# A change to a kernel

A Trainium2 kernel in raw Bass. Each change is traced through the code before it is run; then its result is given, and at the end why.

## The inputs

From the reference program:

~~~python
kernel_name = 'mk_prb_d1_jaxref_r8_0d6f52'
_drawn_inputs = setup_inputs
def setup_inputs(seed: int=0):
    np.random.seed(seed)
    _w = jnp.asarray
    def _L0_attn_setup():
        import jax, jax.numpy as jnp
        import numpy as np
        DIM_IN, DIM_K, DIM_V, N_QUERY = (128, 128, 128, 8)
        def _kaiming_uniform(key, shape):
            fan_in = shape[-2] if len(shape) > 1 else shape[-1]
            gain = 1.0 / np.sqrt(3.0)
            bound = gain * np.sqrt(3.0 / fan_in)
            return jax.random.uniform(key, shape, jnp.float32, -bound, bound)
        key = jax.random.key(seed)
        kx, kq, kk, kv, ko = jax.random.split(key, 5)
        x = jax.random.normal(kx, (4, 256, DIM_IN), dtype=jnp.float32)
        proj_q = _kaiming_uniform(kq, (N_QUERY, DIM_IN, DIM_K))
        proj_k = _kaiming_uniform(kk, (DIM_IN, DIM_K))
        proj_v = _kaiming_uniform(kv, (DIM_IN, DIM_V))
        proj_o = _kaiming_uniform(ko, (N_QUERY, DIM_IN, DIM_V))
        return {'x': x, 'proj_q': proj_q, 'proj_k': proj_k, 'proj_v': proj_v, 'proj_o': proj_o}
    _L0_attn_in = _L0_attn_setup()
    def _L0_ffn_setup():
        import jax, jax.numpy as jnp
        import numpy as np
        A, M, H = (4, 128, 128)
        E, N = (8, 512)
        key = jax.random.key(seed)
        kx, k1, k2 = jax.random.split(key, 3)
        x = jax.random.normal(kx, (A, M, H), dtype=jnp.float32)
        w1 = jax.random.normal(k1, (E, H, N), dtype=jnp.float32) * 0.02
        w2 = jax.random.normal(k2, (E, N, H), dtype=jnp.float32) * 0.02
        return {'x': x, 'w1': w1, 'w2': w2}
    _L0_ffn_in = _L0_ffn_setup()
    _d = {'L0_attn_x': _L0_attn_in['x'], 'L0_attn_proj_q': _L0_attn_in['proj_q'], 'L0_attn_proj_k': _L0_attn_in['proj_k'], 'L0_attn_proj_v': _L0_attn_in['proj_v'], 'L0_attn_proj_o': _L0_attn_in['proj_o'], 'L0_ffn_w1': _L0_ffn_in['w1'], 'L0_ffn_w2': _L0_ffn_in['w2']}
    _x0 = _d['L0_attn_x']
    _d['L0_attn_x'] = jax.random.normal(jax.random.fold_in(jax.random.key(seed), 1), (8, 1024, 128), dtype=_x0.dtype)
    del _x0
    return _d
def setup_inputs(seed=0):
    import zlib
    import numpy as np
    out = dict(_drawn_inputs(seed))
    spreads = {}
    factors = {}
    for name, (base, spread) in spreads.items():
        noise = np.random.default_rng([zlib.crc32(name.encode()), seed]).standard_normal(out[name].shape)
        drawn = base * np.exp(spread * noise) if base else spread * noise
        out[name] = jnp.asarray(drawn.astype(out[name].dtype))
    for name, factor in factors.items():
        out[name] = (out[name] * factor).astype(out[name].dtype)
    return out
~~~

## The kernel

This version passes the check below. Parts that the changes do not touch are left out, as marked.

~~~python
import math
import concourse.bass as bass
from concourse import mybir
from contextlib import ExitStack
F32, F16, U32 = mybir.dt.float32, mybir.dt.float16, mybir.dt.uint32
ALU = mybir.AluOpType
ACT = mybir.ActivationFunctionType
AX_X, AX_XY = mybir.AxisListType.X, mybir.AxisListType.XY
P = 128
EPS = 1e-5
TINY = 2.0 ** -100
EXPONENT = 0x7F800000
LOG_BOOST = math.log(16.0)
def attention_ffn(nc, x, wq, wk, wv, wo, w1, w2, out):
    B, N, D = x.shape
    H = wq.shape[0]
    E, _, M = w1.shape
    assert D == P and N == 1024 and H == 8 and M == 512
    NT = N // P
    HT = NT // 2
    TILES = B * NT
    PAIRS = B * H
    BLOCKS = 2 * PAIRS
    UNITS = 4 * BLOCKS
    PERIODS = UNITS + 9
    MC = M // P
    YW = P + 2
    BANK = 512
    SB = 6
    PR = 4
    RING = 12
    KEEP = 3 * NT
    AHEAD = NT + 2
    FIRST_TILES = ((0, HT), (HT, HT), (NT, AHEAD - NT))
# ... lines 35 to 37 left out
    with ctx:
        def sb(name, shape, dt):
            return ctx.enter_context(nc.sbuf_tensor(name, shape, dt))
        def pb(name, shape, dt=F32):
            return ctx.enter_context(nc.psum_tensor(name, shape, dt))
        def sem(name):
            return ctx.enter_context(nc.semaphore(name))
# ... lines 45 to 51 left out
        var_eps = sb("var_eps", [P, AHEAD + 2], F32)
        rstd = sb("rstd", [P, AHEAD + 2], F32)
        minus_half = sb("minus_half", [P, AHEAD], F32)
        a_hi = sb("a_hi", [P, H, P], F16)
        a_lo = sb("a_lo", [P, H, P], F16)
        c_hi = sb("c_hi", [P, H, YW], F16)
        c_lo = sb("c_lo", [P, H, YW], F16)
        c32 = sb("c32", [P, H * P], F32)
        f32w = sb("f32w", [P, D], F32)
        f_hi = sb("f_hi", [P, D], F16)
        f_lo = sb("f_lo", [P, D], F16)
        amax = sb("amax", [P, 3], F32)
        amax_one = sb("amax_one", [1, 3], F32)
        ones_row = sb("ones_row", [1, P], F32)
        amax_floor = sb("amax_floor", [P, 3], F32)
        scale = sb("scale", [P, 3], F32)
        inv_scale = sb("inv_scale", [P, 3], F32)
        ident = sb("ident", [P, P], F32)
        ident16 = sb("ident16", [P, P], F16)
        centre = sb("centre", [P, P], F32)
        g_hi = sb("g_hi", [P, 2, BANK], F16)
        g_lo = sb("g_lo", [P, 2, BANK], F16)
        key_max = sb("key_max", [P, 2, P], F16)
        minus_max = sb("minus_max", [P, 2, P], F16)
# ... lines 76 to 87 left out
        wkvT = sb("wkvT", [P, 2 * P], F32)
# ... lines 89 to 93 left out
        woT = pr32[:, 3, :]
        s_ps = pb("s_ps", [P, SB * BANK])
        t_ps = pb("t_ps", [P, 2 * BANK])
        q_in, o_in, kv_in = sem("q_in"), sem("o_in"), sem("kv_in")
        x_in = [sem("x_in%d" % n) for n in range(5)]
        w1_in, w2_in = sem("w1_in"), sem("w2_in")
        consts, slot_set = sem("consts"), sem("slot_set")
        transposed, evacuated, kv_ready, folded, c_copied = (
            sem(n) for n in ("transposed", "evacuated", "kv_ready", "folded", "c_copied"))
        wq_first_ready = sem("wq_first_ready")
        amax_ready, amax_rowed, amax_found, amax_spread, scales_a, scales, hi_ready, weights_ready = (
            sem(n) for n in ("amax_ready", "amax_rowed", "amax_found", "amax_spread", "scales_a", "scales", "hi_ready",
                             "weights_ready"))
        ln_stats, ln_mean, ln_var, ln_rstd, ln_xn32, ln_hi, xn_ready = (
            sem(n) for n in ("ln_stats", "ln_mean", "ln_var", "ln_rstd", "ln_xn32", "ln_hi", "xn_ready"))
        xT_ps, xT_ready = sem("xT_ps"), sem("xT_ready")
        g_ps, g_hi_ready, g_lo_ready = sem("g_ps"), sem("g_hi_ready"), sem("g_lo_ready")
        high_done, keys_max, turned, max_found, rowed, bias_ready = (
            sem(n) for n in ("high_done", "keys_max", "turned", "max_found", "rowed", "bias_ready"))
# ... lines 113 to 121 left out
        def x_hi(tile, count=1):
            return xT[:, 0, (tile % KEEP) * P:(tile % KEEP + count) * P]
        def x_lo(tile, count=1):
            return xT[:, 1, (tile % KEEP) * P:(tile % KEEP + count) * P]
        def batch_tile(k):
            return (k // (2 * H)) * NT
        def query_tile(k):
            return batch_tile(k) + (k % 2) * HT
        def head(k):
            return (k // 2) % H
        def bank(u, half):
            at = (2 * u + half) % SB
            return s_ps[:, at * BANK:(at + 1) * BANK]
        def both_banks(u):
            at = (2 * u) % SB
            return s_ps[:, at * BANK:(at + 2) * BANK]
        a_ps = s_ps[:, 4 * BANK:6 * BANK]
        def c_ps(half):
            return s_ps[:, (2 + half) * BANK:(3 + half) * BANK]
        def first_turned(first):
            return (t_ps[:, BANK:2 * BANK] if first == 0 else s_ps[:, 3 * BANK:4 * BANK]).bitcast(F16)
        def summing(n):
            return (n + 1) // 4 - 2
        def sum_bank(k):
            return t_ps[:, (k % 2) * BANK:(k % 2 + 1) * BANK]
        W1_BANK, FOLD_BANK = 0, 1
        FOLDS = {4: 0, 5: 1}
        def turn_bank(n):
            return sum_bank(FOLD_BANK) if n < 4 else sum_bank(summing(n) + 1)
        def maxima_turned(u):
            if u % 4 == 2:
                return bank(u + 1, 1)[:, 0:P // 2].bitcast(F16)
            return turn_bank(u)[:, 0:P // 2].bitcast(F16)
        def maxima_row(u):
            return turn_bank(u + 1)[:, 2 * P:3 * P]
        def ffn_tile(n):
            pair, at = divmod(n, 8)
            late = pair - (PAIRS - NT)
            if at == 4:
                tile = pair - 2 if late < 0 else PAIRS - NT - 1 + 2 * late
            elif at == 0 and late >= 0:
                tile = PAIRS - NT - 2 + 2 * late
            else:
                return None
            return tile if 0 <= tile < TILES else None
        def turn_tile(n):
            pair, at = divmod(n, 8)
            if n == 4:
                return NT
            return pair + NT if at == 0 and pair >= 1 and pair + NT < TILES else None
        def ln_slot(tile):
            return AHEAD + tile % 2
        def ln_tile(pair):
            return pair + AHEAD if 0 <= pair and pair + AHEAD < TILES else None
        def projected(k):
            return bank(4 * (k - 1) + 2, 1) if k >= 1 else sum_bank(0)
        def head_part(k, g):
            return bank(4 * k + 12 + g, 1)
        SPREAD = {5: 1, 9: 2}
        def amax_row(n):
            return bank(0, 0)[0:1, 0:P] if n is None else bank(n + 1, 0)[0:1, 0:P]
        def amax_spread_ps(n):
            return bank(0, 1)[:, 0:1] if n is None else bank(n + 2, 0)[:, 0:1]
        def ffn_part(n):
            return bank(n + 1, 0)[:, 0:D]
        F_CENTRED = 7
        def turned_part(n):
            return bank(n + 1, 0)[:, 0:P].bitcast(F16)
        @block.sync
        def _(sp):
            sp.dma_start(wkv[:, 0, :], wk).then_inc(kv_in, 16)
            sp.dma_start(wkv[:, 1, :], wv).then_inc(kv_in, 16)
            sp.dma_start(xacc[:, 0:HT, :], x_tiles[:, 0:HT, :]).then_inc(x_in[0], 16)
            sp.dma_start(xacc[:, HT:NT, :], x_tiles[:, HT:NT, :]).then_inc(x_in[1], 16)
            sp.dma_start(wo_sb, wo.rearrange("h d v -> d h v")).then_inc(o_in, 16)
            sp.dma_start(xacc[:, NT:AHEAD, :], x_tiles[:, NT:AHEAD, :]).then_inc(x_in[2], 16)
            sp.dma_start(w1_sb[:, :, :], w1.rearrange("e h n -> h e n")).then_inc(w1_in, 16)
            sp.dma_start(xacc[:, AHEAD:2 * NT, :], x_tiles[:, AHEAD:2 * NT, :]).then_inc(x_in[3], 16)
            sp.dma_start(w2_sb[:, :, :, :], w2.rearrange("e (c p) d -> p e c d", p=P)).then_inc(w2_in, 16)
            sp.dma_start(xacc[:, 2 * NT:TILES, :], x_tiles[:, 2 * NT:TILES, :]).then_inc(x_in[4], 16)
            for b in range(B):
                for half in range(2):
                    k = 2 * (b * H + H - 1) + half
                    first = query_tile(k)
                    sp.wait_ge(ffn_added, first + HT)
                    sp.wait_ge(y_added, 2 * k + 2)
                    sp.dma_start(out_tiles[:, first:first + HT, :], xacc[:, first:first + HT, :]).then_inc(stored, 16)
            sp.wait_ge(stored, 16 * 2 * B)
        @block.gpsimd
        def _(pool):
            pool.memset(ident[:, :], 0.0).then_inc(consts, 1)
            pool.memset(minus_half[:, :], -0.5).then_inc(consts, 1)
            pool.wait_ge(consts, 1)
            pool.affine_select(out=ident[:, :], in_=ident[:, :], compare_op=ALU.not_equal, fill=1.0,
                               base=0, pattern=[[-1, P]], channel_multiplier=1).then_inc(consts, 1)
            pool.wait_ge(consts, 3)
            pool.tensor_copy(centre[:, :], ident[:, :]).then_inc(consts, 1)
            pool.wait_ge(consts, 5)
            pool.memset(centre[0:1, :], -1.0).then_inc(consts, 1)
            pool.wait_ge(consts, 6)
            pool.memset(centre[0:1, 0:1], 0.0).then_inc(consts, 1)
            def first_rstd(g):
                first, count = FIRST_TILES[g]
                pool.wait_ge(ln_var, g + 1)
                pool.tensor_tensor(rstd[:, first:first + count], var_eps[:, first:first + count],
                                   minus_half[:, 0:count], ALU.pow).then_inc(ln_rstd, count)
            def xn_low(tile, row, tiles):
                pool.wait_ge(ln_hi, tile + tiles)
                if tile:
                    pool.wait_ge(xn_ready, tile)
                at = tile % KEEP
                pool.tensor_tensor(xn_lo[:, at:at + tiles, 1:D], xn32[:, row:row + tiles, 1:D],
                                   xn_hi[:, at:at + tiles, 1:D], ALU.subtract).then_inc(xn_ready, tiles)
            first_rstd(0)
            first_rstd(1)
            xn_low(0, 0, HT)
            xn_low(HT, HT, HT)
            first_rstd(2)
            def normalise_next(tile):
                pool.wait_ge(ln_rstd, tile + 1)
                pool.wait_ge(ln_hi, tile)
                pool.wait_ge(xn_ready, tile)
                slot = ln_slot(tile)
                pool.tensor_scalar(xn32[:, 0, 1:D], xacc[:, tile, 1:D], mean_var[:, slot, 0:1],
                                   rstd[:, slot:slot + 1], ALU.subtract, ALU.mult).then_inc(ln_xn32, 1)
            def p_low(u):
                pool.wait_ge(p_hi_ready, u + 1)
                pool.tensor_tensor(pr_lo[:, u % RING, :], pr32[:, u % PR, :], pr_hi[:, u % RING, :], ALU.subtract)\
                    .then_inc(p_lo_ready, 1)
            def add_head(k, g, ffn_adds):
                tile = query_tile(k) + 2 * g
                acc = xacc[:, tile:tile + 2, :]
                if ffn_adds >= 1:
                    pool.wait_ge(ffn_added, ffn_adds)
                if k >= 1 or g >= 1:
                    pool.wait_ge(y_added, 2 * k + g)
                pool.wait_ge(y_scaled, 2 * k + g + 1)
                pool.tensor_tensor(acc, acc, y_tmp[:, g, :, :], ALU.add).then_inc(y_added, 1)
            def add_ffn(tile, head_adds):
                acc = xacc[:, tile, :]
                pool.wait_ge(y_added, head_adds)
                pool.wait_ge(ffn_scaled, tile + 1)
                pool.tensor_tensor(acc, acc, ffn_tmp[:, :], ALU.add).then_inc(ffn_added, 1)
            head_adds = ffn_adds = 0
            for n in range(PERIODS + 1):
                k, at = divmod(n, 4)
                if n == 2:
                    xn_low(NT, NT, AHEAD - NT)
                if 1 <= n < UNITS:
                    p_low(n - 1)
                if at == 0 and 0 <= k - 3 < BLOCKS:
                    add_head(k - 3, 0, ffn_adds)
                    head_adds += 1
                if (tile := ffn_tile(n)) is not None:
                    add_ffn(tile, head_adds)
                    ffn_adds += 1
# ... lines 278 to 280 left out
                if (tile := ln_tile(n // 8 - 1)) is not None:
                    if n % 8 == 0:
                        slot = ln_slot(tile)
                        pool.wait_ge(ln_var, tile - AHEAD + len(FIRST_TILES) + 1)
                        pool.tensor_tensor(rstd[:, slot:slot + 1], var_eps[:, slot:slot + 1], minus_half[:, 0:1], ALU.pow)\
                            .then_inc(ln_rstd, 1)
                    if n % 8 == 1:
                        normalise_next(tile)
                    if n % 8 == 4:
                        xn_low(tile, 0, 1)
        @block.scalar
        def _(act):
            act.dma_start(wq_sb, wq.rearrange("h d k -> d h k")).then_inc(q_in, 16)
            act.wait_ge(consts, 3)
            act.activation(ident16[:, :], ident[:, :], ACT.Copy).then_inc(consts, 1)
            def split_high(tile, row, tiles):
                act.wait_ge(ln_xn32, tile + tiles)
                if tile > NT:
                    act.wait_ge(ln_hi, tile)
                at = tile % KEEP
                act.activation(xn_hi[:, at:at + tiles, 1:D], xn32[:, row:row + tiles, 1:D], ACT.Copy)\
                   .then_inc(ln_hi, tiles)
            def empty_w1(e):
                act.wait_ge(w1_turned, e + 1)
                act.activation(w1T[:, e, :], sum_bank(W1_BANK), ACT.Copy).then_inc(w1_evacuated, 1)
            def high_of_a(first, count):
                heads = a_ps.rearrange("p (h k) -> p h k", h=H)[:, first:first + count, :]
                act.activation(a_hi[:, first:first + count, :], heads, ACT.Copy, scale=inv_scale[:, 0:1])\
                   .then_inc(hi_ready, 1)
            def empty_c(half):
                act.wait_ge(folded, half + 2)
                act.activation(c32[:, half * BANK:(half + 1) * BANK], c_ps(half), ACT.Copy).then_inc(c_copied, 1)
            split_high(0, 0, HT)
            split_high(HT, HT, HT)
            act.wait_ge(transposed, 3)
            act.activation(woT, s_ps[:, N:2 * N], ACT.Copy).then_inc(evacuated, 1)
            act.wait_ge(scales, 1)
            high_of_a(0, 1)
            def g_high(k):
                act.wait_ge(g_ps, k + 1)
                act.activation(g_hi[:, k % 2, :], projected(k), ACT.Copy).then_inc(g_hi_ready, 1)
            def exponentials(u):
                act.wait_ge(scores_ready, u + 1)
                if u >= PR:
                    act.wait_ge(p_lo_ready, u - PR + 1)
                act.activation(pr32[:, u % PR, :], both_banks(u), ACT.Exp, bias=boost[:, 0:1], scale=scale[:, 0:1])\
                   .then_inc(exp_done, 1)
            def p_high(u):
                act.wait_ge(exp_done, u + 1)
                if u >= RING:
                    act.wait_ge(pv_done, (u - RING) // 4 + 1)
                act.activation(pr_hi[:, u % RING, :], pr32[:, u % PR, :], ACT.Copy).then_inc(p_hi_ready, 1)
            def t_high(k):
                act.wait_ge(pv_done, k + 1)
                if k >= 1:
                    act.wait_ge(y_ps, 2 * k)
                act.activation(t_hi[:, :], sum_bank(k), ACT.Copy).then_inc(t_hi_ready, 1)
            g_high(0)
            empty_c(0)
            high_of_a(1, H - 1)
            empty_c(1)
            for n in range(PERIODS):
# ... lines 343 to 357 left out
                if n == 7:
                    act.wait_ge(scales, 2)
                    act.activation(c_hi[:, :, 0:P], c32[:, :].rearrange("p (h k) -> p h k", h=H), ACT.Copy,
                                   scale=inv_scale[:, 1:2]).then_inc(hi_ready, 1)
        @block.tensor
        def _(pe):
            def three_pass(dst, lhs_hi, lhs_lo, rhs_hi, rhs_lo, start=True, stop=True):
                pe.matmul(dst, lhs_hi, rhs_hi, start=start, stop=False)
                pe.matmul(dst, lhs_hi, rhs_lo, start=False, stop=False)
                return pe.matmul(dst, lhs_lo, rhs_hi, start=False, stop=stop)
            def keep_going(count):
                for n in range(count):
                    pe.matmul(sum_bank(0).rearrange("p (n c) -> p n c", c=P), ident16[:, :],
                              ident16[:, :].unsqueeze(1).to_broadcast([P, 4, P]), start=True, stop=True)
            pe.wait_ge(consts, 7)
            keep_going(6)
            pe.wait_ge(kv_in, 32)
            for n in range(2):
                last = pe.matmul(t_ps[:, n * P:(n + 1) * P], wkv[:, n, :], centre[:, :], start=True, stop=True)
            last.then_inc(transposed, 1)
            pe.wait_ge(q_in, 16)
            for h in range(H):
                last = pe.transpose(s_ps[:, h * P:(h + 1) * P], wq_sb[:, h, :], ident[:, :])
            last.then_inc(transposed, 1)
            pe.wait_ge(kv_ready, 1)
            keep_going(5)
            pe.wait_ge(evacuated, 1)
            for h in range(H):
                last = pe.matmul(a_ps[:, h * P:(h + 1) * P], wqT[:, h, :], wkvT[:, 0:P], start=True, stop=True)
            last.then_inc(folded, 1)
            pe.wait_ge(o_in, 16)
            for h in range(H):
                last = pe.transpose(s_ps[:, N + h * P:N + (h + 1) * P], wo_sb[:, h, :], ident[:, :])
            last.then_inc(transposed, 1)
            def fold_c(half):
                pe.wait_ge(evacuated, 2)
                if half == 1:
                    pe.wait_ge(xT_ready, NT)
                pe.matmul(c_ps(half), wkvT[:, P:2 * P], woT[:, half * BANK:(half + 1) * BANK], start=True, stop=True)\
                  .then_inc(folded, 1)
            def turn_tiles(first):
                pe.wait_ge(xn_ready, first + HT)
                if first:
                    pe.wait_ge(evacuated, 2)
                for t in range(first, first + HT):
                    at = (t - first) * 2 * P
                    pe.transpose(first_turned(first)[:, at:at + P], xn_hi[:, t, :], ident16[:, :])
                    last = pe.transpose(first_turned(first)[:, at + P:at + 2 * P], xn_lo[:, t, :], ident16[:, :])
                last.then_inc(xT_ps, 1)
            def row_of_amax(weight, n):
                pe.wait_ge(amax_ready, weight + 1)
                pe.matmul(amax_row(n), amax[:, weight:weight + 1], ident[:, :], start=True, stop=True)\
                  .then_inc(amax_rowed, 1)
            def spread_amax(weight, n):
                pe.wait_ge(amax_found, weight + 1)
                pe.matmul(amax_spread_ps(n), ones_row[0:1, :], amax_one[0:1, weight:weight + 1], start=True, stop=True)\
                  .then_inc(amax_spread, 1)
            def turn_w1(e):
                if e == 0:
                    pe.wait_ge(w1_in, 16)
                    pe.wait_ge(g_lo_ready, 1)
                else:
                    pe.wait_ge(w1_evacuated, e)
                for c in range(MC):
                    last = pe.transpose(sum_bank(W1_BANK)[:, c * P:(c + 1) * P], w1_sb[:, e, c * P:(c + 1) * P], ident[:, :])
                last.then_inc(w1_turned, 1)
            def project(k):
                tile = query_tile(k)
                pe.wait_ge(xT_ready, tile + HT)
                three_pass(projected(k), a_hi[:, head(k), :], a_lo[:, head(k), :], x_hi(tile, HT), x_lo(tile, HT))\
                    .then_inc(g_ps, 1)
            def high_pass(u, half):
                k, j = divmod(u, 4)
                if half == 0:
                    if j == 0:
                        pe.wait_ge(g_hi_ready, k + 1)
                        pe.wait_ge(xT_ready, batch_tile(k) + NT)
                    if (tile := ffn_tile(u - 1)) is not None:
                        pe.wait_ge(ffn_scaled, tile + 1)
# ... lines 437 to 464 left out
                if half == 1:
                    last.then_inc(high_done, 1)
            def low_passes(u):
                k, j = divmod(u, 4)
                pe.wait_ge(bias_ready, u + 1)
                if j == 0:
                    pe.wait_ge(g_lo_ready, k + 1)
                for t in range(NT):
                    dst = bank(u, t // HT)[:, (t % HT) * P:(t % HT + 1) * P]
                    pe.matmul(dst, x_hi(batch_tile(k) + t), g_lo[:, k % 2, j * P:(j + 1) * P],
                              start=False, stop=False, skip_group_check=True)
                    last = pe.matmul(dst, x_lo(batch_tile(k) + t), g_hi[:, k % 2, j * P:(j + 1) * P],
                                     start=False, stop=True, skip_group_check=True)
                last.then_inc(scores_ready, 1)
            def turn_keys_max(u):
                pe.wait_ge(keys_max, u + 1)
                if u >= 1:
                    pe.wait_ge(bias_ready, u)
                if u == 7:
                    pe.wait_ge(f_copied, 1)
                if u == 4:
                    pe.wait_ge(w1_evacuated, E)
                pe.transpose(maxima_turned(u), key_max[:, u % 2, :], ident16[:, :]).then_inc(turned, 1)
            def max_to_row(u):
                pe.wait_ge(max_found, u + 1)
                if u == 3:
                    pe.wait_ge(w1_evacuated, E)
                if u % 4 == 2 and summing(u) >= 0:
                    pe.wait_ge(t_lo_ready, summing(u) + 1)
                pe.matmul(maxima_row(u), minus_max[:, u % 2, :], ident16[:, :], start=True, stop=True)\
                  .then_inc(rowed, 1)
# ... lines 496 to 514 left out
            def fold_ffn(e):
                if e == 0:
                    pe.wait_ge(w2_in, 16)
                    pe.wait_ge(w1_evacuated, E)
                    pe.wait_ge(max_found, 4)
                    pe.wait_ge(bias_ready, 3)
                for c in range(MC):
                    last = pe.matmul(sum_bank(FOLD_BANK)[:, 0:D], w1T[:, e, c * P:(c + 1) * P], w2_sb[:, e, c, :],
                                     start=e == 0 and c == 0, stop=e == E - 1 and c == MC - 1)
                if e == E - 1:
                    last.then_inc(f_ps, 1)
            def chunk(n, place, first=True, rest=True):
                if n < 4 and rest:
                    turn_w1(2 * n + place)
                if n in FOLDS and rest:
                    for e in range(2):
                        fold_ffn(4 * FOLDS[n] + 2 * place + e)
                k, t = summing(n), 2 * ((n + 1) % 4) + 1 + place
                if t == NT:
                    k, t = k + 1, 0
                if 0 <= k < BLOCKS:
                    weigh(k, t, first, rest)
            def head_out(k, g):
                c_h, c_l = c_hi[:, head(k), :], c_lo[:, head(k), :]
                dst = head_part(k, g)
                for q in range(2):
                    cols = slice((2 * g + q) * P, (2 * g + q + 1) * P)
                    last = three_pass(dst[:, q * 256:q * 256 + YW], t_hi[:, cols], t_lo[:, cols], c_h, c_l)
                last.then_inc(y_ps, 1)
            def small_products(n):
                k, at = divmod(n, 4)
                if 2 <= n <= UNITS + 1:
                    pe.wait_ge(exp_done, n - 1)
                if n == 1:
                    pe.wait_ge(weights_ready, 2)
                if n == F_CENTRED:
                    pe.wait_ge(f_copied, 1)
                    pe.matmul(ffn_part(n), centre[:, :], f32w[:, :], start=True, stop=True).then_inc(f_ps, 1)
                if n in SPREAD:
                    row_of_amax(SPREAD[n], n)
                if n - 1 in SPREAD:
                    spread_amax(SPREAD[n - 1], n - 1)
                if at == 1 and k + 1 < BLOCKS:
                    project(k + 1)
                if at == 3 and 0 <= k - 2 < BLOCKS:
                    if k == 2:
                        pe.wait_ge(weights_ready, 3)
                    pe.wait_ge(t_lo_ready, k - 1)
                    if k >= 3:
                        pe.wait_ge(y_scaled, 2 * (k - 2))
                    head_out(k - 2, 0)
                if (tile := ffn_tile(n)) is not None:
                    pe.wait_ge(weights_ready, 4)
                    three_pass(ffn_part(n), x_hi(tile), x_lo(tile), f_hi[:, :], f_lo[:, :]).then_inc(ffn_ps, 1)
                if (tile := turn_tile(n)) is not None:
                    pe.wait_ge(xn_ready, tile + 1)
                    pe.transpose(turned_part(n)[:, 0:P], xn_hi[:, tile % KEEP, :], ident16[:, :])
                    pe.transpose(turned_part(n)[:, P:2 * P], xn_lo[:, tile % KEEP, :], ident16[:, :]).then_inc(xT_ps, 1)
                if at == 0 and 0 <= k - 3 < BLOCKS:
                    head_out(k - 3, 1)
            keep_going(8)
            row_of_amax(0, None)
            turn_tiles(0)
            spread_amax(0, None)
            keep_going(5)
            pe.wait_ge(weights_ready, 1)
            project(0)
            turn_tiles(HT)
            fold_c(0)
            for n in range(PERIODS):
                at = n % 4
                if n < UNITS:
                    high_pass(n, 0)
                if 1 <= n <= UNITS and at != 3:
                    max_to_row(n - 1)
                if n < UNITS:
                    high_pass(n, 1)
                if 1 <= n <= UNITS and at == 3:
                    max_to_row(n - 1)
                if n == 0:
                    fold_c(1)
                chunk(n, 0)
                small_products(n)
                if 1 <= n <= UNITS:
                    low_passes(n - 1)
                if at == 2:
                    chunk(n, 1, rest=False)
# ... lines 602 to 605 left out
        def _(dve):
            dve.memset(xn_hi[:, :, 0:1], 1.0).then_inc(slot_set, 1)
            dve.memset(xn_lo[:, :, 0:1], 0.0).then_inc(slot_set, 1)
            dve.memset(boost[:, :], LOG_BOOST).then_inc(slot_set, 1)
            dve.memset(c_hi[:, :, P:YW], 0.0).then_inc(slot_set, 1)
            dve.memset(c_lo[:, :, P:YW], 0.0).then_inc(slot_set, 1)
            dve.memset(minus_max[:, :, :], 0.0).then_inc(slot_set, 1)
            dve.wait_ge(slot_set, 6)
            dve.memset(c_hi[0:1, :, P:P + 1], 1.0).then_inc(slot_set, 1)
            dve.memset(ones_row[:, :], 1.0).then_inc(slot_set, 1)
            dve.wait_ge(slot_set, 8)
            def tile_mean(slot):
                dve.bn_aggr(mean_var[:, slot, :], stats[:, slot, :]).then_inc(ln_mean, 1)
            def normalise(tile, slot, row):
                dve.tensor_scalar(xn32[:, row, 1:D], xacc[:, tile, 1:D], mean_var[:, slot, 0:1],
                                  rstd[:, slot:slot + 1], ALU.subtract, ALU.mult).then_inc(ln_xn32, 1)
            def split_high(tile, row, tiles):
                dve.wait_ge(ln_xn32, tile + tiles)
                dve.wait_ge(ln_hi, tile)
                at = tile % KEEP
                dve.tensor_copy(xn_hi[:, at:at + tiles, 1:D], xn32[:, row:row + tiles, 1:D]).then_inc(ln_hi, tiles)
            def find_amax(n, source):
                dve.tensor_reduce(amax[:, n:n + 1], source, AX_X, ALU.max, apply_absolute_value=True)\
                   .then_inc(amax_ready, 1)
            def reduce_amax(weight, n):
                dve.wait_ge(amax_rowed, weight + 1)
                dve.tensor_reduce(amax_one[0:1, weight:weight + 1], amax_row(n), AX_X, ALU.max).then_inc(amax_found, 1)
            def power_of_two(weight, n):
                dve.wait_ge(amax_spread, weight + 1)
                dve.tensor_scalar_max(amax_floor[:, weight:weight + 1], amax_spread_ps(n), TINY).then_inc(scales_a, 1)
                dve.wait_ge(scales_a, 2 * weight + 1)
                dve.tensor_scalar(scale[:, weight:weight + 1].bitcast(U32), amax_floor[:, weight:weight + 1].bitcast(U32),
                                  EXPONENT, None, ALU.bitwise_and).then_inc(scales_a, 1)
                dve.wait_ge(scales_a, 2 * weight + 2)
                dve.reciprocal(inv_scale[:, weight:weight + 1], scale[:, weight:weight + 1]).then_inc(scales, 1)
                dve.wait_ge(scales, weight + 1)
            def low_of_a(first, count):
                heads = a_ps.rearrange("p (h k) -> p h k", h=H)[:, first:first + count, :]
                dve.wait_ge(hi_ready, 1 if first == 0 else 2)
                dve.scalar_tensor_tensor(out=a_lo[:, first:first + count, :], in0=heads, scalar=inv_scale[:, 0:1],
                                         in1=a_hi[:, first:first + count, :], op0=ALU.mult, op1=ALU.subtract)\
                   .then_inc(weights_ready, 1)
            dve.wait_ge(transposed, 1)
            dve.tensor_copy(wkvT[:, :], t_ps[:, 0:2 * P]).then_inc(kv_ready, 1)
            def tile_stats(g):
                first, count = FIRST_TILES[g]
                dve.wait_ge(x_in[g], 16)
                for t in range(first, first + count):
                    dve.bn_stats(stats[:, t, :], xacc[:, t, :]).then_inc(ln_stats, 1)
            def tile_means(g):
                first, count = FIRST_TILES[g]
                for t in range(first, first + count):
                    dve.wait_ge(ln_stats, t + 1)
                    tile_mean(t)
                dve.wait_ge(ln_mean, first + count)
                dve.tensor_scalar_add(var_eps[:, first:first + count], mean_var[:, first:first + count, 1], EPS)\
                   .then_inc(ln_var, 1)
            def normalise_first(g, begin=0, end=HT):
                first, count = FIRST_TILES[g]
                dve.wait_ge(ln_rstd, first + count)
                for t in range(first + begin, first + min(end, count)):
                    normalise(t, t, t)
            def copy_first(first):
                dve.wait_ge(xT_ps, first // HT + 1)
                dve.tensor_copy(xT[:, :, first * P:(first + HT) * P].rearrange("p k (t c) -> p k t c", c=P),
                                first_turned(first).rearrange("p (t k c) -> p k t c", k=2, c=P)).then_inc(xT_ready, HT)
            tile_stats(0)
            wq_turned = s_ps[:, 0:N].rearrange("p (h d) -> p h d", h=H)
            dve.wait_ge(transposed, 2)
            dve.tensor_copy(wq_first[:, :], wq_turned[:, :, 0]).then_inc(wq_first_ready, 1)
            dve.wait_ge(wq_first_ready, 1)
            dve.tensor_tensor(wqT, wq_turned, wq_first[:, :].unsqueeze(2).to_broadcast([P, H, P]), ALU.subtract)\
               .then_inc(evacuated, 1)
            tile_means(0)
            tile_stats(1)
            tile_means(1)
            normalise_first(0)
            dve.wait_ge(folded, 1)
            find_amax(0, a_ps)
            normalise_first(1, 0, 2)
            reduce_amax(0, None)
            normalise_first(1, 2, 4)
            power_of_two(0, None)
            copy_first(0)
            low_of_a(0, 1)
            tile_stats(2)
            tile_means(2)
            copy_first(HT)
            def g_low(k):
                dve.wait_ge(g_hi_ready, k + 1)
                dve.tensor_tensor(g_lo[:, k % 2, :], projected(k), g_hi[:, k % 2, :], ALU.subtract).then_inc(g_lo_ready, 1)
            def max_of_keys(u):
                dve.wait_ge(high_done, u + 1)
                dve.tensor_reduce(key_max[:, u % 2, :], both_banks(u).rearrange("p (t q) -> p q t", q=P),
                                  AX_X, ALU.max).then_inc(keys_max, 1)
            def find_max(u):
                dve.wait_ge(turned, u + 1)
                dve.tensor_reduce(minus_max[:, u % 2, 0:1], maxima_turned(u), AX_X, ALU.max, negate=True)\
                   .then_inc(max_found, 1)
            def place_bias(u):
                k, j = divmod(u, 4)
                dve.wait_ge(rowed, u + 1)
                if j == 0:
                    dve.wait_ge(g_lo_ready, k + 1)
                dve.tensor_copy(g_lo[0:1, k % 2, j * P:(j + 1) * P], maxima_row(u)[0:1, :]).then_inc(bias_ready, 1)
            def p_low_last():
                u = UNITS - 1
                dve.wait_ge(p_hi_ready, u + 1)
                dve.tensor_tensor(pr_lo[:, u % RING, :], pr32[:, u % PR, :], pr_hi[:, u % RING, :], ALU.subtract)\
                   .then_inc(p_lo_ready, 1)
            def t_low(k):
                dve.wait_ge(t_hi_ready, k + 1)
                dve.tensor_tensor(t_lo[:, :], sum_bank(k), t_hi[:, :], ALU.subtract).then_inc(t_lo_ready, 1)
            def scale_head(k, g):
                count = 2 * k + g + 1
                y = head_part(k, g).rearrange("p (q c) -> p q c", c=256)
                dve.wait_ge(y_ps, count)
                dve.reciprocal(recip[:, g, :], y[:, :, P]).then_inc(y_recip, 1)
                if count > 2:
                    dve.wait_ge(y_added, count - 2)
                dve.wait_ge(y_recip, count)
                dve.scalar_tensor_tensor(out=y_tmp[:, g, :, :], in0=y[:, :, 0:D], scalar=scale[:, 1:2],
                                         in1=recip[:, g, :].unsqueeze(2).to_broadcast([P, 2, D]),
                                         op0=ALU.mult, op1=ALU.mult).then_inc(y_scaled, 1)
            def scale_ffn(n, tile):
                dve.wait_ge(ffn_ps, tile + 1)
                if tile >= 1:
                    dve.wait_ge(ffn_added, tile)
                dve.tensor_scalar(ffn_tmp[:, :], ffn_part(n), scale[:, 2:3], None, ALU.mult).then_inc(ffn_scaled, 1)
            def copy_turned(n, tile):
                at = (tile % KEEP) * P
                dve.wait_ge(xT_ps, tile - NT + 3)
                dve.tensor_copy(xT[:, :, at:at + P], turned_part(n)[:, 0:2 * P].rearrange("p (k c) -> p k c", k=2))\
                   .then_inc(xT_ready, 1)
            def between_maxima(n):
# ... lines 741 to 763 left out
                    dve.wait_ge(f_ps, 2)
                    dve.tensor_copy(f32w[:, :], ffn_part(n)).then_inc(f_copied, 1)
                if n == 10:
                    dve.tensor_scalar(f_hi[:, :], f32w[:, :], inv_scale[:, 2:3], None, ALU.mult).then_inc(hi_ready, 1)
            def before_bias(n):
                pair, at = divmod(n, 8)
                if at == 0 and (tile := ln_tile(pair)) is not None:
                    if pair == 0:
                        dve.wait_ge(x_in[3], 16)
                    if tile == 2 * NT:
                        dve.wait_ge(x_in[4], 16)
                    dve.bn_stats(stats[:, ln_slot(tile), :], xacc[:, tile, :]).then_inc(ln_stats, 1)
                if at == 1 and (tile := ln_tile(pair)) is not None:
                    dve.wait_ge(ln_stats, tile + 1)
                    dve.wait_ge(ln_xn32, tile - 1)
                    tile_mean(ln_slot(tile))
                if at == 3 and (tile := ln_tile(pair)) is not None:
                    dve.wait_ge(ln_mean, tile + 1)
                    slot = ln_slot(tile)
                    dve.tensor_scalar_add(var_eps[:, slot:slot + 1], mean_var[:, slot, 1:2], EPS).then_inc(ln_var, 1)
                if n < 4:
                    dve.wait_ge(w1_turned, 2 * n + 2)
                    dve.tensor_copy(w1T[:, 2 * n + 1, :], sum_bank(W1_BANK)).then_inc(w1_evacuated, 1)
                if n == 0:
                    normalise_first(2)
                if n == 1:
                    split_high(NT, NT, AHEAD - NT)
                if n == 4:
                    dve.wait_ge(c_copied, 2)
                    find_amax(1, c32[:, :])
                if n == 8:
                    dve.wait_ge(f_copied, 2)
                    find_amax(2, f32w[:, :])
                if n == 8:
                    dve.wait_ge(hi_ready, 3)
                    dve.scalar_tensor_tensor(out=c_lo[:, :, 0:P], in0=c32[:, :].rearrange("p (h k) -> p h k", h=H),
                                             scalar=inv_scale[:, 1:2], in1=c_hi[:, :, 0:P],
                                             op0=ALU.mult, op1=ALU.subtract).then_inc(weights_ready, 1)
                if n == 11:
                    dve.wait_ge(hi_ready, 4)
                    dve.scalar_tensor_tensor(out=f_lo[:, :], in0=f32w[:, :], scalar=inv_scale[:, 2:3], in1=f_hi[:, :],
                                             op0=ALU.mult, op1=ALU.subtract).then_inc(weights_ready, 1)
# ... lines 806 to 818 left out
            dve.wait_ge(y_scaled, 2 * BLOCKS)
            dve.wait_ge(ffn_added, TILES)
            dve.wait_ge(y_added, 2 * BLOCKS - 4)
            dve.tensor_tensor(xacc[:, last:last + 2, :], xacc[:, last:last + 2, :], y_tmp[:, 1, :, :], ALU.add)\
               .then_inc(y_added, 1)
_INS = ['L0_attn_x', 'L0_attn_proj_q', 'L0_attn_proj_k', 'L0_attn_proj_v', 'L0_attn_proj_o', 'L0_ffn_w1', 'L0_ffn_w2']
def kernel(**inputs):
# ... lines 826 to 831 left out
    for name in _INS:
        a = _np.ascontiguousarray(inputs[name])
        arrays[f"in_{name}_dram"] = a
        args.append(nc.dram_tensor(f"in_{name}_dram", a.shape, _mybir.dt.from_np(a.dtype), kind="ExternalInput").ap())
    shape = inputs['L0_attn_x'].shape
    args.append(nc.dram_tensor("out_0_dram", shape, _mybir.dt.float32, kind="ExternalOutput").ap())
# ... lines 838 to 841 left out
~~~

## The check

Each version is built for the chip and then run in the instruction-level simulator with its race detector on. The run must end, and the outputs must be finite and agree with the reference within bounds. A version can fail by a data race, a semaphore race, a deadlock, NaN or inf, wrong values, a read of memory that it has not written, or a refusal by the build. The simulator fills memory that was never written with NaN and refuses most reads of bytes that still belong to an earlier tile.

## Change 1, to the kernel above

~~~diff
--- before.py
+++ after.py
@@ -60,7 +60,7 @@
         f32w = sb("f32w", [P, D], F32)
         f_hi = sb("f_hi", [P, D], F16)
         f_lo = sb("f_lo", [P, D], F16)
-        amax = sb("amax", [P, 3], F32)
+        amax = sb("amax", [P, 4], F32)
         amax_one = sb("amax_one", [1, 3], F32)
         ones_row = sb("ones_row", [1, P], F32)
         amax_floor = sb("amax_floor", [P, 3], F32)
@@ -97,7 +97,7 @@
         q_in, o_in, kv_in = sem("q_in"), sem("o_in"), sem("kv_in")
         x_in = [sem("x_in%d" % n) for n in range(5)]
         w1_in, w2_in = sem("w1_in"), sem("w2_in")
-        consts, slot_set = sem("consts"), sem("slot_set")
+        consts, rounded, slot_set = sem("consts"), sem("rounded"), sem("slot_set")
         transposed, evacuated, kv_ready, folded, c_copied = (
             sem(n) for n in ("transposed", "evacuated", "kv_ready", "folded", "c_copied"))
         wq_first_ready = sem("wq_first_ready")
@@ -166,7 +166,7 @@
             return tile if 0 <= tile < TILES else None
         def turn_tile(n):
             pair, at = divmod(n, 8)
-            if n == 4:
+            if n == 12:
                 return NT
             return pair + NT if at == 0 and pair >= 1 and pair + NT < TILES else None
         def ln_slot(tile):
@@ -179,7 +179,7 @@
             return bank(4 * k + 12 + g, 1)
         SPREAD = {5: 1, 9: 2}
         def amax_row(n):
-            return bank(0, 0)[0:1, 0:P] if n is None else bank(n + 1, 0)[0:1, 0:P]
+            return bank(0, 0)[0:1, 0:2 * P] if n is None else bank(n + 1, 0)[0:1, 0:P]
         def amax_spread_ps(n):
             return bank(0, 1)[:, 0:1] if n is None else bank(n + 2, 0)[:, 0:1]
         def ffn_part(n):
@@ -216,9 +216,9 @@
                                base=0, pattern=[[-1, P]], channel_multiplier=1).then_inc(consts, 1)
             pool.wait_ge(consts, 3)
             pool.tensor_copy(centre[:, :], ident[:, :]).then_inc(consts, 1)
+            pool.wait_ge(consts, 4)
+            pool.memset(centre[0:1, :], -1.0).then_inc(consts, 1)
             pool.wait_ge(consts, 5)
-            pool.memset(centre[0:1, :], -1.0).then_inc(consts, 1)
-            pool.wait_ge(consts, 6)
             pool.memset(centre[0:1, 0:1], 0.0).then_inc(consts, 1)
             def first_rstd(g):
                 first, count = FIRST_TILES[g]
@@ -236,7 +236,6 @@
             first_rstd(1)
             xn_low(0, 0, HT)
             xn_low(HT, HT, HT)
-            first_rstd(2)
             def normalise_next(tile):
                 pool.wait_ge(ln_rstd, tile + 1)
                 pool.wait_ge(ln_hi, tile)
@@ -265,7 +264,9 @@
             head_adds = ffn_adds = 0
             for n in range(PERIODS + 1):
                 k, at = divmod(n, 4)
-                if n == 2:
+                if n == 0:
+                    first_rstd(2)
+                if n == 4:
                     xn_low(NT, NT, AHEAD - NT)
                 if 1 <= n < UNITS:
                     p_low(n - 1)
@@ -292,7 +293,7 @@
         def _(act):
             act.dma_start(wq_sb, wq.rearrange("h d k -> d h k")).then_inc(q_in, 16)
             act.wait_ge(consts, 3)
-            act.activation(ident16[:, :], ident[:, :], ACT.Copy).then_inc(consts, 1)
+            act.activation(ident16[:, :], ident[:, :], ACT.Copy).then_inc(rounded, 1)
             def split_high(tile, row, tiles):
                 act.wait_ge(ln_xn32, tile + tiles)
                 if tile > NT:
@@ -308,12 +309,12 @@
                 act.activation(a_hi[:, first:first + count, :], heads, ACT.Copy, scale=inv_scale[:, 0:1])\
                    .then_inc(hi_ready, 1)
             def empty_c(half):
-                act.wait_ge(folded, half + 2)
+                act.wait_ge(folded, half + 3)
                 act.activation(c32[:, half * BANK:(half + 1) * BANK], c_ps(half), ACT.Copy).then_inc(c_copied, 1)
             split_high(0, 0, HT)
-            split_high(HT, HT, HT)
             act.wait_ge(transposed, 3)
             act.activation(woT, s_ps[:, N:2 * N], ACT.Copy).then_inc(evacuated, 1)
+            split_high(HT, HT, HT)
             act.wait_ge(scales, 1)
             high_of_a(0, 1)
             def g_high(k):
@@ -369,8 +370,9 @@
                 for n in range(count):
                     pe.matmul(sum_bank(0).rearrange("p (n c) -> p n c", c=P), ident16[:, :],
                               ident16[:, :].unsqueeze(1).to_broadcast([P, 4, P]), start=True, stop=True)
-            pe.wait_ge(consts, 7)
-            keep_going(6)
+            pe.wait_ge(rounded, 1)
+            keep_going(5)
+            pe.wait_ge(consts, 6)
             pe.wait_ge(kv_in, 32)
             for n in range(2):
                 last = pe.matmul(t_ps[:, n * P:(n + 1) * P], wkv[:, n, :], centre[:, :], start=True, stop=True)
@@ -384,7 +386,8 @@
             pe.wait_ge(evacuated, 1)
             for h in range(H):
                 last = pe.matmul(a_ps[:, h * P:(h + 1) * P], wqT[:, h, :], wkvT[:, 0:P], start=True, stop=True)
-            last.then_inc(folded, 1)
+                if h % HT == HT - 1:
+                    last.then_inc(folded, 1)
             pe.wait_ge(o_in, 16)
             for h in range(H):
                 last = pe.transpose(s_ps[:, N + h * P:N + (h + 1) * P], wo_sb[:, h, :], ident[:, :])
@@ -405,8 +408,10 @@
                     last = pe.transpose(first_turned(first)[:, at + P:at + 2 * P], xn_lo[:, t, :], ident16[:, :])
                 last.then_inc(xT_ps, 1)
             def row_of_amax(weight, n):
-                pe.wait_ge(amax_ready, weight + 1)
-                pe.matmul(amax_row(n), amax[:, weight:weight + 1], ident[:, :], start=True, stop=True)\
+                pe.wait_ge(amax_ready, weight + 2)
+                if weight == 0:
+                    pe.matmul(amax_row(n)[:, P:2 * P], amax[:, 3:4], ident[:, :], start=True, stop=True)
+                pe.matmul(amax_row(n)[:, 0:P], amax[:, weight:weight + 1], ident[:, :], start=True, stop=True)\
                   .then_inc(amax_rowed, 1)
             def spread_amax(weight, n):
                 pe.wait_ge(amax_found, weight + 1)
@@ -572,15 +577,14 @@
                     pe.transpose(turned_part(n)[:, P:2 * P], xn_lo[:, tile % KEEP, :], ident16[:, :]).then_inc(xT_ps, 1)
                 if at == 0 and 0 <= k - 3 < BLOCKS:
                     head_out(k - 3, 1)
-            keep_going(8)
+            keep_going(2)
             row_of_amax(0, None)
             turn_tiles(0)
             spread_amax(0, None)
-            keep_going(5)
+            keep_going(6)
             pe.wait_ge(weights_ready, 1)
             project(0)
             turn_tiles(HT)
-            fold_c(0)
             for n in range(PERIODS):
                 at = n % 4
                 if n < UNITS:
@@ -592,6 +596,7 @@
                 if 1 <= n <= UNITS and at == 3:
                     max_to_row(n - 1)
                 if n == 0:
+                    fold_c(0)
                     fold_c(1)
                 chunk(n, 0)
                 small_products(n)
@@ -645,8 +650,6 @@
                 dve.scalar_tensor_tensor(out=a_lo[:, first:first + count, :], in0=heads, scalar=inv_scale[:, 0:1],
                                          in1=a_hi[:, first:first + count, :], op0=ALU.mult, op1=ALU.subtract)\
                    .then_inc(weights_ready, 1)
-            dve.wait_ge(transposed, 1)
-            dve.tensor_copy(wkvT[:, :], t_ps[:, 0:2 * P]).then_inc(kv_ready, 1)
             def tile_stats(g):
                 first, count = FIRST_TILES[g]
                 dve.wait_ge(x_in[g], 16)
@@ -670,26 +673,28 @@
                 dve.tensor_copy(xT[:, :, first * P:(first + HT) * P].rearrange("p k (t c) -> p k t c", c=P),
                                 first_turned(first).rearrange("p (t k c) -> p k t c", k=2, c=P)).then_inc(xT_ready, HT)
             tile_stats(0)
+            dve.wait_ge(transposed, 1)
+            dve.tensor_copy(wkvT[:, :], t_ps[:, 0:2 * P]).then_inc(kv_ready, 1)
+            tile_means(0)
+            tile_stats(1)
             wq_turned = s_ps[:, 0:N].rearrange("p (h d) -> p h d", h=H)
             dve.wait_ge(transposed, 2)
             dve.tensor_copy(wq_first[:, :], wq_turned[:, :, 0]).then_inc(wq_first_ready, 1)
             dve.wait_ge(wq_first_ready, 1)
             dve.tensor_tensor(wqT, wq_turned, wq_first[:, :].unsqueeze(2).to_broadcast([P, H, P]), ALU.subtract)\
                .then_inc(evacuated, 1)
-            tile_means(0)
-            tile_stats(1)
             tile_means(1)
             normalise_first(0)
             dve.wait_ge(folded, 1)
-            find_amax(0, a_ps)
+            find_amax(3, a_ps[:, 0:BANK])
+            dve.wait_ge(folded, 2)
+            find_amax(0, a_ps[:, BANK:2 * BANK])
             normalise_first(1, 0, 2)
             reduce_amax(0, None)
             normalise_first(1, 2, 4)
             power_of_two(0, None)
             copy_first(0)
             low_of_a(0, 1)
-            tile_stats(2)
-            tile_means(2)
             copy_first(HT)
             def g_low(k):
                 dve.wait_ge(g_hi_ready, k + 1)
@@ -767,6 +772,9 @@
                     dve.tensor_scalar(f_hi[:, :], f32w[:, :], inv_scale[:, 2:3], None, ALU.mult).then_inc(hi_ready, 1)
             def before_bias(n):
                 pair, at = divmod(n, 8)
+                if n == 0:
+                    tile_stats(2)
+                    tile_means(2)
                 if at == 0 and (tile := ln_tile(pair)) is not None:
                     if pair == 0:
                         dve.wait_ge(x_in[3], 16)
@@ -775,7 +783,8 @@
                     dve.bn_stats(stats[:, ln_slot(tile), :], xacc[:, tile, :]).then_inc(ln_stats, 1)
                 if at == 1 and (tile := ln_tile(pair)) is not None:
                     dve.wait_ge(ln_stats, tile + 1)
-                    dve.wait_ge(ln_xn32, tile - 1)
+                    if tile >= AHEAD + 2:
+                        dve.wait_ge(ln_xn32, tile - 1)
                     tile_mean(ln_slot(tile))
                 if at == 3 and (tile := ln_tile(pair)) is not None:
                     dve.wait_ge(ln_mean, tile + 1)
@@ -784,9 +793,9 @@
                 if n < 4:
                     dve.wait_ge(w1_turned, 2 * n + 2)
                     dve.tensor_copy(w1T[:, 2 * n + 1, :], sum_bank(W1_BANK)).then_inc(w1_evacuated, 1)
-                if n == 0:
+                if n == 1:
                     normalise_first(2)
-                if n == 1:
+                if n == 2:
                     split_high(NT, NT, AHEAD - NT)
                 if n == 4:
                     dve.wait_ge(c_copied, 2)
~~~

### Trace

1. Hunks in the diff's order.
- `amax` grows to [P, 4].
- New semaphore `rounded`.
- `turn_tile` returns NT at n = 12, formerly at n = 4.
- `amax_row(None)` becomes 256 columns wide.
- Pool waits on `consts` become 4 and 5.
- `first_rstd(2)` moves into Pool period 0, and `xn_low(NT, ...)` into period 4.
- `ident16` increments `rounded`.
- `empty_c` waits for `half + 3`.
- ACT's `split_high(HT)` moves after the `woT` copy.
- PE waits for `rounded` 1, then `consts` 6.
- `folded` increments twice in the a fold.
- `row_of_amax` waits for `weight + 2` and makes an extra row for weight 0.
- `keep_going` counts change, and `fold_c(0)` moves into period 0.
- On DVE, the `wkvT` copy, `tile_means(0)` and `tile_stats(1)` are reordered. `find_amax` is split in two. Stats and means for group 2 move into `before_bias(0)`. The `ln_xn32` wait is guarded. `normalise_first(2)` goes to n = 1 and the DVE `split_high` to n = 2.

2. `consts`. The Pool memsets give 1 and 2, `affine_select` 3, the `centre` copy 4, the -1 row 5, the corner 6. Each Pool step waits for the full count before it, and PE waits for 6 before using `centre` or `ident`. `keep_going(5)` ahead of that reads only `ident16`, whose sole writer increments `rounded`. ACT's `wait_ge(consts, 3)` covers `ident`. Nothing is left over here.

3. `folded`. The a fold increments at h = 3 and h = 7 (`h % HT == HT - 1`), giving 1 and 2. `fold_c(0)` gives 3 and `fold_c(1)` 4. `empty_c` waits for 3 and 4, which match.

Could DVE's first reduction collide with PE? `a_ps` is banks 4 and 5. Heads 0 to 3 fill bank 4 and heads 4 to 7 bank 5. `find_amax(3, a_ps[:, 0:BANK])` reads bank 4 while PE writes bank 5. The Trainium skill's PSUM page says that different banks do not collide, so this is safe.

4. `amax`. The `find_amax(3, ...)` and `find_amax(0, ...)` increments give `amax_ready` 1 and 2; weights 1 and 2 then give 3 and 4. `wait_ge(amax_ready, weight + 2)` asks for 2, 3, 4. For weight 0 two rows go to bank 0, columns 128 to 255 and then 0 to 127, each with start=True. The second start clears bits, not data, by the PSUM page, so the first row survives. `reduce_amax(0, None)` reads all 256 columns. PE matmuls complete in order, so the increment on the second covers the first. For other n, `[:, 0:P]` is the whole old slice. The maximum is still over all heads.

5. Start-up waits on DVE: `x_in[0]`, `transposed` 1, `kv_ready`, `x_in[1]`, `transposed` 2, `evacuated` 1, `ln_rstd` 4, `folded` 1 and 2. PE needs `kv_ready` and `evacuated` 1, both given before DVE waits for `folded`. Pool's `first_rstd(0)` needs only `ln_var` 1. ACT's `woT` copy waits for `transposed` 3, which PE gives after the a fold and which does not depend on `split_high(HT)`. No cycle among these.

6. `fold_c(0)` after `high_pass(0, 1)`. ACT sits in `empty_c(0)` until `folded` 3, and `high_pass(0, ...)` needs `g_hi_ready` 1, which ACT's `g_high(0)` supplied earlier. It writes bank 2, last read by the `woT` copy, closed by `pe.wait_ge(evacuated, 2)`. The waits before `high_pass(1, ...)` are partly left out.

7. Group 2 of the layer norm. `before_bias(0)` does stats and means for tiles 8 and 9, giving `ln_var` 3. Pool's `first_rstd(2)` in period 0 gives `ln_rstd` 10. DVE normalises at n = 1 (`ln_xn32` 10) and splits at n = 2 (`ln_hi` 10). Pool's `xn_low` at n = 4 then gives `xn_ready` 10.

At n = 1 tile 10 would have waited for `ln_xn32` 9 while the count is still 8; the guard `if tile >= AHEAD + 2` removes that wait. Slots 10 and 11 have no earlier user, so tiles 10 and 11 need none. This chain holds.

8. `turn_tile`, by hand. At n = 8: `divmod(8, 8)` is pair 1, at 0, so it returns 1 + 8 = 9. At n = 12 it now returns 8. At n = 16 it returns 10. Tile 9 is therefore turned before tile 8, where the old order was 8 (n = 4), 9 (n = 8), 10.

Does the count in `copy_turned` follow that order? It says `dve.wait_ge(xT_ps, tile - NT + 3)`: tile 8 asks for 3, tile 9 asks for 4, tile 10 asks for 5. The two `turn_tiles` calls give `xT_ps` 2. PE's `small_products(8)` transposes tile 9 and brings it to 3. The next increment comes from `small_products(12)`, tile 8. So the copy of tile 9 waits for a value that PE reaches only at n = 12.

9. Can PE get to n = 12 while DVE waits? The call to `copy_turned` is in lines not printed, but its source is `turned_part(n)`, that is `bank(n + 1, 0)`. For n = 8 this is `bank(9, 0)`, index 18 % 6 = 0, which `high_pass(9, 0)` is to overwrite in the next period. The copy therefore belongs to DVE's work around period 8 or 9.

With DVE stopped there, later `max_of_keys`, `find_max` and `place_bias` do not run, since DVE's queue is in order. On PE, `max_to_row(n - 1)` waits for `max_found` n and `low_passes(n - 1)` for `bias_ready` n, in each period up to 12. In period 12 `max_to_row(11)` alone needs `max_found` 12, and it precedes `small_products(12)`. PE stops, `xT_ps` stays at 3, and DVE waits for 4.

10. Could another increment supply the missing count? `xT_ps` is incremented only in `turn_tiles` (twice) and at the end of the `turn_tile` branch. No n between 8 and 12 yields a tile: n = 9, 10 and 11 have at = 1, 2 and 3. The cycle is complete on every schedule.

11. Weighing. The amax split, the `folded` counts, `rounded` and the moved layer-norm group all close. The swap of tiles 8 and 9 against the tile-numbered wait does not: DVE needs `xT_ps` 4 near period 8, and PE gives it only in period 12, behind DVE's own maxima. The one unseen piece is the call site of `copy_turned`; a much later call would meet an overwritten bank instead. The forecast is a hang around period 8 to 10.

Verdict before the run: it deadlocks (chance of passing: 3 in 100).

### Result

The version deadlocked.

~~~text
DeadlockException: Deadlock detected!
simulate(): machine quiescent with 12 timeline(s) still parked — deadlock:
  Core 0: PE waits for DVE, DVE waits for PE.
  Core 0: PE is stuck at I-7221 (EventSemaphore, just before kernel.py:468): xT_ready (Sem135) is 8 and must be >= 10. DVE I-30800 (TensorCopy, kernel.py:743) would add 1, but DVE is stuck at it; 55 more instructions would add to it.
  Core 0: DVE is stuck at I-30800 (TensorCopy, kernel.py:743): xT_ps (Sem134) is 3 and must be >= 4. PE I-7380 (Matmult, kernel.py:577) would add 1, but comes 134 instructions after I-7221, where PE is stuck; 54 more instructions would add to it.
  Core 0: ACT is stuck at I-2924 (Activation, kernel.py:322): g_ps (Sem136) is 3 and must be >= 4. PE I-7241 (Matmult, kernel.py:368) would add 1, but comes 17 instructions after I-7221, where PE is stuck; 124 more instructions would add to it.
  Core 
~~~

## Trying a fix

Steps 8 and 9 found the cycle: DVE needs `xT_ps` 4 and has 3. PE parks earlier than step 9 had it, at `xT_ready` 10, likely in left-out lines of `high_pass(9, 0)`. The repair must turn tile 8 before tile 9, after period 4's `xn_low`.

~~~diff
--- before.py
+++ after.py
@@ -167,7 +167,9 @@
         def turn_tile(n):
             pair, at = divmod(n, 8)
+            if n == 8:
+                return NT
             if n == 12:
-                return NT
-            return pair + NT if at == 0 and pair >= 1 and pair + NT < TILES else None
+                return NT + 1
+            return pair + NT if at == 0 and pair >= 2 and pair + NT < TILES else None
         def ln_slot(tile):
             return AHEAD + tile % 2
~~~

Tiles 8, 9 and 10 turn at n = 8, 12 and 16, so `xT_ps` reaches 3, 4 and 5 in the order `copy_turned` expects. At n = 12 `bank(13, 0)` is free: `exp_done` 11 covers `exponentials(10)`, `ffn_tile(12)` is None and `head_out(0, 1)` uses the other half. The risk is that left-out call sites do not follow `turn_tile` at n = 12, or that the hang hid a later fault; neither looks likely. Chance of passing: 80 in 100.

The patched version passed the check.

The run confirms that tile order 8, 9, 10 at n = 8, 12, 16 meets the counts and that no fault hidden by the hang fails the check; the patched version was not run on a chip. The patch cures the fault without an added wait. It gives up turning tile 8 at n = 12, and moves tile 9 there from n = 8. That `high_pass(9, 0)` holds PE's wait remains a guess at left-out lines. The "must" before the patch is too strong: setting the waits on `xT_ps` and `xT_ready` by the order of turning is another possible repair, not tried here.

## Why change 1 failed

The rule: a count cannot be met by an increment queued behind a wait that itself needs the waiter. Here the waits in `copy_turned` come from the tile's number, while the increments come in the order in which `turn_tile` yields tiles. In the kernel before the change tile 8 came at n = 4, ahead of tile 9, so the two agreed. PE's own wait is out of step too: `xT_ready` is 8, the stuck copy would make it 9, and PE waits for 10, so lowering the wait in `copy_turned` alone would not have freed PE. A chip would hang too: the Trainium skill's hang page names unsatisfiable semaphore waits as a cause (not run).

The trace in hindsight. The forecast was right. Step 8 decided it: tile 9's copy asks for one more `xT_ps` than n = 8 brings.

Step 9 does not name the wait at which PE stopped: `max_to_row(11)` does need `max_found` 12, but PE was parked earlier, at `xT_ready`. Step 2's "Each Pool step waits for the full count before it" is false: `affine_select` follows two memsets but waits for `consts` 1. Step 5 lists `kv_ready` and `evacuated` 1 among the waits on DVE, which is false: the printed DVE code increments them and PE waits for them.

Step 11's "The one unseen piece is the call site of `copy_turned`" is false: the wait that stopped PE is unprinted too. Step 9 rested on that unseen call; the result settles that DVE reached the copy.

To carry over. When a change moves an item in a sequence whose waits are computed from the item's number, list the new order and check, for the producer's waits and the consumer's, that each wait value covers the item's own increment and counts none that is queued behind a wait needing the waiter.
